# A change to a kernel

A Trainium2 kernel in raw Bass. Each change is traced through the code before it is run; then its result is given, and at the end why.

## The inputs

From the reference program:

~~~python
kernel_name = 'mk_recurrent_d2_jaxref_r8_1112e0'
~~~

The reference program's inputs, by name, type and shape:

~~~text
L0_attn_x: float32 [16, 256, 128]
L0_attn_W_qkv: float32 [384, 128]
L0_attn_W_out: float32 [128, 128]
L0_attn_b_out: float32 [128]
L0_ffn_gate_w: float32 [128, 8]
L0_ffn_w1: float32 [8, 128, 64]
L0_ffn_b1: float32 [8, 64]
L0_ffn_w2: float32 [8, 64, 128]
L0_ffn_b2: float32 [8, 128]
L1_attn_theta_K: float32 [128, 128]
L1_attn_theta_V: float32 [128, 128]
L1_attn_theta_Q: float32 [128, 128]
L1_attn_W0: float32 [128, 128]
L1_attn_b0: float32 [128]
L1_ffn_Wg: float32 [128, 8]
L1_ffn_W1: float32 [8, 128, 512]
L1_ffn_b1: float32 [8, 512]
L1_ffn_W2: float32 [8, 512, 128]
L1_ffn_b2: float32 [8, 128]
~~~

## The kernel

This version passes the check below. Parts that the changes do not touch are left out, as marked.

~~~python
from contextlib import ExitStack
import concourse.bass as bass
from concourse import mybir
F32 = mybir.dt.float32
BF16 = mybir.dt.bfloat16
I32 = mybir.dt.int32
U32 = mybir.dt.uint32
ALU = mybir.AluOpType
ACT = mybir.ActivationFunctionType
AX = mybir.AxisListType
P = 128
LN_EPS = 1e-5
ATT_EPS = 1e-6
NORM_EPS = 1e-9
LR = 0.01
RSQRT_SEED = 0x5F3759DF
EXP_FLOOR = -87.0
HUGE = float(1 << 60)
TILES = 4
LEVELS = 7
BASE = 16
FIRST = BASE.bit_length() - 1
BLOCKS = P // BASE
DIAG = BASE * (BASE + 1)
TILE_ROOM = BLOCKS * BASE * (P + 1)
NEWTON = 3
HALVES = 2
UNIT = HALVES * P
RING = 4
ROW = P + 2
COL_ID, COL_W = P, P + 1
CHOICES = 2
ENDS = ((0, 1), (1, 3), (3, 5), (5, 7), (7, 8))
ENDS_PE = (3, 4)
STORES = (0, 1, 2, 5, 6, 3, 4, 7)
YBUFS = 4
SLOT = P // TILES
PARTS = 3
XBUFS = 5
HALF = P // 2
GATES_LAG = 2
FIRST_IDLE = 12
IDLE = 2
WIDE = (0, 1, 6, 7)
FIRST_X = 2
ROOTS_TO = {0: 1, 1: 3, 3: 8}
ORDER = (
# ... lines 48 to 96 left out
def two_block_kernel(nc, x, W_qkv, W_out, b_out, gate_w, w1_0, b1_0, w2_0, b2_0,
                     theta_K, theta_V, theta_Q, W0, b0, Wg, W1, b1, W2, b2, out):
    seqs, seq_len, D = x.shape
    E = gate_w.shape[1]
    HID0 = E * w1_0.shape[2]
    F = W1.shape[2]
    assert D == P and seq_len == 2 * P
    n_tiles = seqs * seq_len // P
    groups = n_tiles // TILES
    J0 = HID0 // P
    JF = F // P
    HT = E * JF
    tokens = n_tiles * P
    REGION = tokens + UNIT
    MIN_UNITS = 3
    FIRST_UNITS = 1
    FIRST_ALL = FIRST_UNITS * E
    FILLINGS = 2 + RING
    GROUP_SENDS = 16 * CHOICES * TILES
    GW = TILES * P
    RATE = 2.0 * LR / D
    x_rows = x.rearrange("s (h p) d -> p (s h) d", p=P)
    out_rows = out.rearrange("s (h p) d -> p (s h) d", p=P)
    routed = nc.dram_tensor("routed", (E * REGION, ROW), F32, kind="Internal").ap()
    results = nc.dram_tensor("results", (CHOICES * tokens + (FILLINGS + YBUFS) * UNIT, D), F32, kind="Internal").ap()
    n_room = nc.dram_tensor("n_room", (TILES, TILE_ROOM), F32, kind="Internal").ap()
    inv_room = nc.dram_tensor("inv_room", (2, TILES, TILE_ROOM), F32, kind="Internal").ap()
    def whole_rows(room):
        return room[..., 0:P * P]
    def diagonal_blocks(room):
        return (room.rearrange("t (b x) -> (t b) x", b=BLOCKS)[:, 0:BASE * P]
                .rearrange("n (r c) -> n r c", c=P)[:, :, 0:BASE])
    ctx = ExitStack()
    with ctx:
        def sb(name, shape, dt=F32):
            return ctx.enter_context(nc.sbuf_tensor(name, shape, dt))
        def banks(name):
            return ctx.enter_context(nc.psum_tensor(name, [P, 2, 512], F32))
        def sem(name):
            return ctx.enter_context(nc.semaphore(name))
        x_all = sb("x_all", [P, n_tiles, D])
        w1_all = sb("w1_all", [P, E, F])
# ... lines 139 to 160 left out
        ident = sb("ident", [P, P])
# ... lines 162 to 165 left out
        before = sb("before", [P, P], BF16)
        ones_b = sb("ones_b", [P, P], BF16)
        region0 = sb("region0", [P, E])
# ... lines 169 to 190 left out
        GT = 2 * TILES
# ... lines 192 to 212 left out
        filled = sb("filled", [P, E])
        send = [sb(f"send{i}", [P, CHOICES, TILES, ROW]) for i in range(2)]
        cnt_f = sb("cnt_f", [1, E])
        cnt_i = sb("cnt_i", [1, E], I32)
        units_i = sb("units_i", [1, E], I32)
        bound_f = sb("bound_f", [1, E + 1])
        table = sb("table", [1, 2 * E + 2], I32)
        kT = sb("kT", [P, GW])
        qT = sb("qT", [P, GW])
        nT = [sb(f"nT_{i}", [P, TILES, P]) for i in range(2)]
        qkT = [sb(f"qkT_{i}", [P, TILES, P]) for i in range(2)]
        crossT = [sb(f"crossT_{i}", [P, TILES, P]) for i in range(2)]
        inv = [sb(f"inv_{i}", [P, 2, TILES, P]) for i in range(2)]
        xinvT, xinv = ([m[:, k, :, :] for m in inv] for k in range(2))
# ... lines 227 to 240 left out
        y_to = sb("y_to", [P, YBUFS, HALVES], U32)
        spare = sb("spare", [P, YBUFS, HALVES], I32)
        silu_first = sb("silu_first", [P, 1])
        y_wt = sb("y_wt", [P, HALVES])
        def mix1(first, end):
            return w1_all[:, first:end, :].rearrange("p g (t d) -> p (g t) d", d=D)
        res_lower = [w1_all[:, g, :].rearrange("p (a d) -> p a d", d=D) for g in range(groups - 1)] + [nT[0][:, :, :]]
        res_higher = [w2_all[:, g * TILES:(g + 1) * TILES, :] for g in range(groups)]
        psA, psB, psC, psD = (banks(n) for n in ("psA", "psB", "psC", "psD"))
        def rank_bank(g):
            return (psC[:, 1, GW - (TILES + 1) * E:GW] if g == groups - 1 else psA[:, 1, P:P + (TILES + 1) * E])
        def sum_ps_of(g):
            return (psD, psA, psB, psC)[g // 2][:, g % 2, :]
        def tiles(ps, n=TILES):
            return ps.rearrange("p (t d) -> p t d", d=P)[:, 0:n, :]
        def pairs(ps):
            return ps[:, :, :].rearrange("p b (t d) -> p b t d", t=2)
        def by_pair(m):
            return m.rearrange("p (b t) d -> p b t d", b=2)
# ... lines 260 to 275 left out
        apart = sem("apart")
        table_ready = sem("table_ready")
        fill_in = sem("fill_in")
        prefilled = sem("prefilled")
        inv_zeroed = sem("inv_zeroed")
        n_out = sem("n_out")
        n_base_in = sem("n_base_in")
        inv_out = sem("inv_out")
        inv_in = sem("inv_in")
        all_landed = sem("all_landed")
        lower_in = [sem(f"lower_in{g}") for g in range(groups)]
        res_in = [sem(f"res_in{g}") for g in range(groups)]
        S = {n: sem(n) for n in (
            "roots0_ready", "roots1_ready", "xn0_ready", "xt0_ps", "xt0_ready", "v0_ps", "v0_ready", "lg0_read", "k0_ps", "k0_ready", "q0_ps",
            "q0_ready", "d_ready", "th_ready", "tanh_ready", "sel0_ready", "selb_ready", "tok_ready", "weights_ready",
            "kv0_ps", "kv0_ready", "selT_ps", "selT_ready", "att_ps", "z0_ready", "s0_raw", "s0_ready",
            "hid0_ps", "hg0_ready", "y0_ps", "gg0_ready", "silu0_ready", "x1_ready", "xn1_ready",
# ... lines 293 to 307 left out
            "hid_ps",
            "gelu_ready",
            "h1_free",
            "yb_ready",
            "yw_ready",
            *(f"y_sent{i}" for i in range(YBUFS)),
            "out_ps",
            "y_landed",
            "sum_ps", "mix_ready", "silu1_ready", "x2_ready", "x3_ps", "x3_ready", "x_out",
        )}
        SEEDED = {"y_landed": YBUFS, "unit_in": 1, "ring_free": RING, "h1_free": JF,
                  "gelu_ready": JF, "yw_ready": HALVES}
        def wait_on(eng, name, value):
            eng.wait_ge(S[name], value + SEEDED.get(name, 0))
        def blocks(m, lv, odd):
            return m.rearrange("p t (n a b) -> p t n a b", a=2, b=1 << lv)[:, :, :, odd, :]
        def halves(ps, lv, odd, g):
            if g in WIDE:
                return blocks(tiles(ps), lv, odd)
            return packed(ps, lv)
        def packed(ps, lv):
            return ps[:, 0:TILES * HALF].rearrange("p (t n b) -> p t n b", t=TILES, b=1 << lv)
        assert J0 == 4 and BASE == 16 and LEVELS == 7 and E == 8
        def gate_tiles(p):
            first = 0 if p < groups else TILES
            return slice(first, GT if p >= GATES_LAG else TILES)
        def first_pass(eng, work, unit_work):
            for entry in ORDER:
                g, step = entry.split(" ", 1)
                if g == "U":
                    what, *k = step.split()
                    unit_work(what, *map(int, k))
                else:
                    work(step, int(g))
        def resid_banks(g):
            return psD if g < FIRST_X else psC if g == groups - 1 else psB
        MAX_UNITS = (CHOICES * tokens) // UNIT + MIN_UNITS * E
        def unit_bounds(eng, first=0, last=E + 1):
            eng.wait_ge(table_ready, 1)
            return [eng.value_load(table[0:1, e:e + 1], min_val=FIRST_ALL, max_val=MAX_UNITS)
                    for e in range(first, last)]
        def other_units(eng, bounds, hid, out, between=lambda: None):
            for e in range(E):
                hid(bounds[e], e)
                out(bounds[e] - 1, e - 1 if e else E - 1, e)
                with eng.Fori(bounds[e] + 1, bounds[e + 1]) as u:
                    hid(u, e)
                    out(u - 1, e, e)
            between()
            out(bounds[E] - 1, E - 1, None)
        block = ctx.enter_context(nc.Block())
        @block.sync
        def _(sp):
            sp.dma_start(x_all[:, 0:TILES, :], x_rows[:, 0:TILES, :]).then_inc(x_in[0], 16)
            for n, w in ((NAT_Q, W_qkv[0:D, :]), (NAT_K, W_qkv[D:2 * D, :]),
                         (NAT_V, W_qkv[2 * D:3 * D, :]), (NAT_OUT, W_out),
# ... lines 364 to 389 left out
            def load_unit(u, row):
                wait_on(sp, "unit_in", u * 16)
                sp.sem_inc(apart, 1)
                wait_on(sp, "ring_free", u - RING + 1)
                sp.dma_start(ring[:, bass.ds(u % RING, 1), :, :].rearrange("p r a d -> p (r a) d"),
                             routed[bass.ds(row, UNIT), :].rearrange("(a p) d -> p a d", p=P)
                             ).then_inc(S["unit_in"], 16)
            def work(step, g):
# ... lines 398 to 405 left out
                elif step == "diag":
# ... lines 407 to 417 left out
                    elif g == 3:
                        sp.dma_start(b2_all[:, :, :].rearrange("p e d -> p (e d)"),
                                     b2.rearrange("(a e) d -> a (e d)", a=1).broadcast_to([P, E * D])).then_inc(w_l1, 16)
                elif step == "base":
                    if g == 0:
# ... lines 423 to 438 left out
            def unit_work(what, k=0):
                if what == "fill":
                    sp.wait_ge(table_ready, 1)
                    for e in range(E):
                        free = sp.value_load(table[0:1, E + 1 + e:E + 2 + e], min_val=e * REGION,
                                             max_val=e * REGION + tokens)
                        sp.dma_start(routed[bass.ds(free, UNIT), :].rearrange("(a p) d -> p a d", p=P),
                                     fill[:, e % 2, :, :]).then_inc(fill_in, 16)
                elif what == "load":
                    if k == 0:
                        wait_on(sp, "rows_landed", groups - 1)
                        sp.sem_inc(apart, 1)
                    load_unit(k, k % E * REGION + k // E * UNIT)
# ... lines 452 to 456 left out
            for e in range(E):
                with sp.Fori(bounds[e], bounds[e + 1]) as u:
                    load_unit(u, nc.s_assert_within((u - bounds[e] + FIRST_UNITS) * UNIT + e * REGION,
                                                    e * REGION, e * REGION + tokens))
            wait_on(sp, "unit_in", bounds[E] * 16)
            sp.sem_inc(apart, 1)
            sp.sem_inc(S["unit_in"], 2 * 16)
            def load_results(c, to, signal):
                for g in range(groups):
                    at = c * tokens + g * GW
                    sp.dma_start(to[g], results[at:at + GW, :].rearrange("(p t) d -> p t d", t=TILES)
                                 ).then_inc(signal[g], 16)
            wait_on(sp, "y_landed", bounds[E - 1])
            load_results(0, res_lower, lower_in)
            sp.wait_ge(all_landed, 1)
            load_results(1, res_higher, res_in)
            by_dve = 0
            for g in STORES:
                if g in ENDS_PE:
                    sp.wait_ge(S["x3_ready"], ENDS_PE.index(g) + 1)
                else:
                    by_dve += 1
                    sp.wait_ge(S["x2_ready"], by_dve)
                sp.dma_start(out_rows[:, g * TILES:(g + 1) * TILES, :],
                             x_all[:, g * TILES:(g + 1) * TILES, :]).then_inc(S["x_out"], 16)
            sp.wait_ge(S["x_out"], 16 * groups)
        @block.gpsimd
        def _(pool):
            done = [0]
            def ordered(ins):
                ins.then_inc(pool_order, 1)
                done[0] += 1
                pool.wait_ge(pool_order, done[0])
# ... lines 490 to 556 left out
            pool.sem_inc(S["y_landed"], SEEDED["y_landed"])
            def work(step, g):
                par = g % 2
                def ready(*names):
                    for n in names:
                        wait_on(pool, n, g + 1)
                    pool.sem_inc(apart, 1)
# ... lines 564 to 570 left out
                elif step.startswith("send"):
# ... lines 572 to 578 left out
                    for c in range(CHOICES):
                        pool.indirect_dma_start(
                            routed[:, :], bass.IndirectOffsetOnAxis(ap=slot[par][:, c, t:t + 1], axis=0),
                            send[par][:, c, t, :], None).then_inc(S["rows_sent"], 16)
            def send_results(u, buf):
                for a in range(HALVES):
                    wait_on(pool, "yw_ready", u * HALVES + a + 1)
                    pool.sem_inc(apart, 1)
                    pool.indirect_dma_start(
                        results[:, :], bass.IndirectOffsetOnAxis(ap=y_to[:, buf, a:a + 1], axis=0),
                        yw[:, buf, a, :], None).then_inc(S[f"y_sent{buf}"], 16)
                if not (isinstance(u, int) and u == 0):
                    pool.wait_ge(S[f"y_sent{(buf - 1) % YBUFS}"], (u - buf + (YBUFS if buf else 0)) * (16 * HALVES // YBUFS))
                    pool.sem_inc(S["y_landed"], 1)
            def unit_work(what, k=0):
                if what == "sent":
                    pool.wait_ge(S["rows_sent"], groups * GROUP_SENDS)
                    pool.sem_inc(S["rows_landed"], 1)
                elif what == "out":
                    send_results(k, k % YBUFS)
# ... lines 599 to 602 left out
                                         max_val=MAX_UNITS + YBUFS - 1)
            assert FIRST_ALL % YBUFS == 0
            with pool.Fori(FIRST_ALL, rounds_end, YBUFS) as u:
                for buf in range(YBUFS):
                    send_results(u + buf if buf else u, buf)
            pool.wait_ge(S[f"y_sent{YBUFS - 1}"], rounds_end * (16 * HALVES // YBUFS))
            pool.sem_inc(all_landed, 1)
        def load_small(act):
            act.dma_start(b1_nat[0:HT, :], b1.rearrange("e (j p) -> (e j) p", p=P)).then_inc(w_nat, 16)
            act.dma_start(b1_nat[HT:HT + J0, :], b1_0.rearrange("e h -> (e h)")
                          .rearrange("(j p) -> j p", p=P)).then_inc(w_nat, 16)
            act.dma_start(wv_gate0[:, D:], gate_w).then_inc(w_gates, 16)
            act.dma_start(res_gate1[:, D:], Wg).then_inc(w_gates, 16)
        @block.tensor
        def _(pe):
            mm = nc.tensor.matmul
            tr = nc.tensor.transpose
            def idle_products(n, to=psC[:, 1, 0:P]):
                for _ in range(n):
                    mm(to, ident[:, :], ident[:, :], start=True, stop=True)
# ... lines 623 to 631 left out
            tr(psD[:, 1, 3 * P:3 * P + HT + J0], b1_nat[:, :],
               ident[0:HT + J0, 0:HT + J0]).then_inc(prep_ps, 1)
            pe.sem_inc(S["h1_free"], SEEDED["h1_free"])
            def col(t):
                return slice(t * P, (t + 1) * P)
            def work(step, g):
                def ready(name, per=1, k=1):
                    wait_on(pe, name, g * per + k)
# ... lines 640 to 643 left out
                elif step == "wv":
                    pe.wait_ge(prep_sb, 1)
                    mm(psB[:, 0, 0:P], nat[:, NAT_V, :], woutT, start=True, stop=True).then_inc(prep_ps, 1)
                elif step == "weights":
                    pe.wait_ge(prep_sb, 3)
                    mm(psC[:, 0, 0:P], nat[:, NAT_TQ, :], w0T, start=True, stop=True)
                    mm(psB[:, 1, 0:P], nat[:, NAT_TK, :], w0T, start=True, stop=True).then_inc(prep_ps, 1)
                elif step == "xt0":
                    ready("xn0_ready")
# ... lines 653 to 880 left out
            def turn(u):
                pe.wait_ge(S["xu_ready"], u + 1)
                for a in range(HALVES):
                    last = tr(psB[:, 0, col(a)], xu[:, a, :], ident[:, :])
                last.then_inc(S["xuT_ps"], 1)
            def hid(u, e):
                pe.wait_ge(S["xuT_ready"], u + 1)
                for j in range(JF):
                    if j % 2 == 0:
                        wait_on(pe, "gelu_ready", (u - 1) * JF + j + 2)
                    last = mm(psA[:, j // 2, (j % 2) * UNIT:(j % 2 + 1) * UNIT],
                              w1_all[:, e, j * P:(j + 1) * P], xuT[:, :], start=True, stop=True)
                    if j % 2:
                        last.then_inc(S["hid_ps"], 1)
                turn(u + 1)
            def out(u, f, e):
                wait_on(pe, "yw_ready", u * HALVES)
                if e is None:
                    for a in range(HALVES):
                        for k in range(JF):
                            if a == 0:
                                wait_on(pe, "gelu_ready", u * JF + k + 1)
                            last = mm(psC[:, a, 0:D], h1T[:, k, a * P:(a + 1) * P],
                                      w2_all[:, f * JF + k, :], start=(k == 0), stop=(k == JF - 1))
                            if a == HALVES - 1:
                                last.then_inc(S["h1_free"], 1)
                        if a == 0:
                            last.then_inc(S["out_ps"], 1)
                    return
                for k in range(JF):
                    wait_on(pe, "gelu_ready", u * JF + k + 1)
                    for a in range(HALVES):
                        last = mm(psC[:, a, 0:D], h1T[:, k, a * P:(a + 1) * P],
                                  w2_all[:, f * JF + k, :], start=(k == 0), stop=(k == JF - 1))
                        if a == 0 and k == JF - 1:
                            last.then_inc(S["out_ps"], 1)
                    last.then_inc(S["h1_free"], 1)
            def first_out(u):
                wait_on(pe, "yw_ready", u * HALVES)
                for a in range(HALVES):
                    for k in range(JF):
                        if a == 0:
                            wait_on(pe, "gelu_ready", u * JF + k + 1)
                        last = mm(psB[:, 1, col(a)], h1T[:, k, a * P:(a + 1) * P],
                                  w2_all[:, u % E * JF + k, :], start=(k == 0), stop=(k == JF - 1))
                        if a == HALVES - 1:
                            last.then_inc(S["h1_free"], 1)
                    if a == 0:
                        last.then_inc(S["out_ps"], 1)
            def unit_work(what, k=0):
                if what == "first":
                    pe.wait_ge(w_l1, 16 * 3)
                    wait_on(pe, "s0_raw", groups)
                    wait_on(pe, "gg0_ready", groups)
                    wait_on(pe, "res_ready", groups - 1)
                    wait_on(pe, "lg1_read", groups - 1)
                    wait_on(pe, "rank_read", groups - 1)
                    turn(0)
                elif what == "hid":
                    load_bounds(BOUNDS_BY[k])
                    hid(k, k % E)
                elif what == "out":
                    first_out(k)
            bounds = []
            BOUNDS_BY = [min(max(2 * (k - 3), 0) + (k == FIRST_ALL - 1), E + 1) for k in range(FIRST_ALL)]
            def load_bounds(upto):
                if len(bounds) < upto:
                    bounds.extend(unit_bounds(pe, len(bounds), upto))
            first_pass(pe, work, unit_work)
            def lower(g):
                pe.wait_ge(lower_in[g], 16)
                if g == 0:
                    wait_on(pe, "s1_ready", groups)
                elif g == 4:
                    pe.wait_ge(S["xuT_ready"], bounds[E] + 1)
                elif g == 6:
                    wait_on(pe, "yw_ready", bounds[E] * HALVES)
                mm(sum_ps_of(g), ident[:, :], res_lower[g], start=True, stop=False)
            other_units(pe, bounds, hid, out, lambda: lower(0))
            for g in range(1, groups):
                lower(g)
            for g in range(groups):
                pe.wait_ge(res_in[g], 16)
                mm(sum_ps_of(g), ident[:, :], res_higher[g], start=False, stop=True).then_inc(S["sum_ps"], 1)
            for n, g in enumerate(ENDS_PE):
                pe.wait_ge(S["silu1_ready"], n + 1)
                mm(sum_ps_of(n), ident[:, :], x_all[:, g * TILES:(g + 1) * TILES, :], start=True, stop=False)
            for n, g in enumerate(ENDS_PE):
                pe.wait_ge(S["mix_ready"], g + 1)
                mm(sum_ps_of(n), ident[:, :], w1_all[:, g, :], start=False, stop=True).then_inc(S["x3_ps"], 1)
        @block.scalar
        def _(act):
            load_small(act)
            f = nc.scalar.activation
            act.sem_inc(S["gelu_ready"], SEEDED["gelu_ready"])
            def normalise(to, g, rstd, shift, first, signal):
                for t in range(TILES):
                    last = f(to[:, t, 0:D], x_all[:, g * TILES + t, :], ACT.Identity,
                             scale=rstd[:, first + t:first + t + 1], bias=shift[:, first + t:first + t + 1])
                last.then_inc(S[signal], 1)
            def work(step, g):
                par = g % 2
                def ready(name, per=1, k=1):
                    wait_on(act, name, g * per + k)
                if step == "wout":
                    act.wait_ge(prep_ps, 1)
                    f(wT[:, 0:4, :], tiles(psD[:, 0, :]), ACT.Copy).then_inc(prep_sb, 1)
                elif step == "wv":
                    act.wait_ge(prep_ps, 3)
                    f(wv_gate0[:, 0:D], psB[:, 0, 0:P], ACT.Copy).then_inc(prep_sb, 1)
                elif step == "weights":
                    f(wT[:, 4:7, :], tiles(psD[:, 1, :], 3), ACT.Copy)
                    f(b1T[:, :], psD[:, 1, 3 * P:3 * P + HT + J0], ACT.Copy).then_inc(prep_sb, 1)
                    act.wait_ge(prep_ps, 4)
                    f(m_out[:, :], psC[:, 0, 0:P], ACT.Copy).then_inc(prep_sb, 1)
                elif step == "cb0":
                    act.wait_ge(w_small, 16 * 2)
                    f(cb0[:, :], bias_rows[:, 1, :], ACT.Copy, scale=RATE).then_inc(prep_sb, 1)
                elif step == "ln0":
                    wait_on(act, "roots0_ready", 1 + sum(n <= g for n in ROOTS_TO if n))
                    if g:
                        wait_on(act, "xt0_ps", g)
                    normalise(xn, g, rstd0, shift0, g * TILES, "xn0_ready")
                elif step == "norm1":
                    ready("roots1_ready")
                    if g >= 2:
                        wait_on(act, "rows_landed", g - 1)
                    normalise(send[par][:, 0], g, rstd1, shift1, 0, "xn1_ready")
                elif step == "xt0":
                    ready("xt0_ps")
                    f(xnT0[par][:, :], psA[:, 0, :], ACT.Copy).then_inc(S["xt0_ready"], 1)
                elif step == "v":
                    ready("v0_ps")
                    f(by_pair(v0[:, :, :])[:, :, :, 0:D], pairs(psA)[:, :, :, 0:D],
                      ACT.Copy).then_inc(S["v0_ready"], 1)
                elif step == "kv":
                    ready("kv0_ps")
# ... lines 1018 to 1071 left out
                elif step == f"join{LEVELS - 1}":
                    lv = LEVELS - 1
                    ready(f"join{lv}_ps")
                    f(xinvT[par][0:HALF, :, HALF:P],
                      psD[0:HALF, 1, 0:TILES * HALF].rearrange("p (t d) -> p t d", t=TILES),
                      ACT.Copy).then_inc(S[f"xinvT{lv}_ready"], 1)
                elif step.startswith("half"):
                    lv = int(step[4:])
                    ready(f"p{lv}_ps")
                    f(blocks(pn, lv, 0), halves(psD[:, 0, :], lv, 0, g),
                      ACT.Copy).then_inc(S[f"p{lv}_ready"], 1)
                elif step == "turn":
                    ready("xt_ps")
                    f(xinv[par][0:HALF, :, 0:HALF],
                      psD[0:HALF, 0, 0:TILES * HALF].rearrange("p (t d) -> p t d", t=TILES),
                      ACT.Copy).then_inc(S[f"xinv{LEVELS - 2}_ready"], 1)
                elif step == "u1":
                    ready("u1_ps")
                    f(upd[:, 0::2, :], tiles(psD[:, 0, :], 2), ACT.Copy).then_inc(S["u1_ready"], 1)
                elif step == "u2":
                    ready("u2_ps")
                    f(upd[:, 1::2, :], tiles(psD[:, 0, :], 2), ACT.Copy).then_inc(S["u2_ready"], 1)
            def turned(u):
                act.wait_ge(S["xuT_ps"], u + 1)
                f(xuT[:, :], psB[:, 0, 0:UNIT], ACT.Copy).then_inc(S["xuT_ready"], 1)
            def gelus(u, e):
                for j in range(JF):
                    n = e * JF + j
                    if j % 2 == 0:
                        act.wait_ge(S["hid_ps"], u * (JF // 2) + j // 2 + 1)
                    wait_on(act, "h1_free", (u - 1) * JF + j + 1)
                    f(h1T[:, j, :], psA[:, j // 2, (j % 2) * UNIT:(j % 2 + 1) * UNIT], ACT.Gelu,
                      bias=b1T[:, n:n + 1]).then_inc(S["gelu_ready"], 1)
            def out(u, f, e):
                if e is not None:
                    gelus(u + 1, e)
            def unit_work(what, k=0):
                if what == "first":
                    turned(0)
                elif what == "hid":
                    turned(k + 1)
                elif what == "gelu":
                    gelus(0, 0)
                elif what == "out":
                    gelus(k + 1, (k + 1) % E)
                    if k > FIRST_ALL // 2 - 1:
                        bounds.extend(unit_bounds(act, len(bounds), len(bounds) + (E + 1) // 3))
            bounds = []
            first_pass(act, work, unit_work)
            other_units(act, bounds, lambda u, e: turned(u + 1), out)
            f(silu_first[:, :], b1T[:, 0:1], ACT.Silu)
            for g in range(groups):
                act.wait_ge(S["sum_ps"], g + 1)
                f(w1_all[:, g, :], sum_ps_of(g), ACT.Silu).then_inc(S["silu1_ready"], 1)
            for n, g in enumerate(ENDS_PE):
                act.wait_ge(S["x3_ps"], n + 1)
                f(x_all[:, g * TILES:(g + 1) * TILES, :], tiles(sum_ps_of(n)), ACT.Copy).then_inc(S["x3_ready"], 1)
        @block.vector
        def _(dve):
            v = nc.vector
            counted = [0]
            def link(ins):
                ins.then_inc(dve_order, 1)
                counted[0] += 1
                dve.wait_ge(dve_order, counted[0])
            def wait_apart(value, *signals):
                for s in signals:
                    dve.wait_ge(S[s], value)
                dve.sem_inc(apart, 1)
            def weight_products():
                dve.wait_ge(prep_ps, 4)
                dve.wait_ge(prep_sb, 3)
                dve.sem_inc(apart, 1)
                v.tensor_tensor(res_gate1[:, 0:D], tvT, psB[:, 1, 0:P], ALU.subtract).then_inc(prep_dve, 1)
                dve.wait_ge(prep_dve, 1)
                v.tensor_scalar(res_gate1[:, 0:D], res_gate1[:, 0:D], RATE, None, ALU.mult).then_inc(prep_dve, 1)
                dve.sem_inc(S["ring_free"], SEEDED["ring_free"])
                dve.sem_inc(S["yw_ready"], SEEDED["yw_ready"])
                v.tensor_copy(filled[:, :], region0[:, :]).then_inc(prep_dve, 1)
                dve.wait_ge(prep_dve, 3)
            def split_b2():
# ... lines 1153 to 1170 left out
            def moments(stats, mv, first, n, x_first):
                for t in range(n):
                    last = v.bn_stats(stats[:, first + t, :], x_all[:, x_first + t:x_first + t + 1, :])
                link(last)
                for t in range(n):
                    last = v.bn_aggr(mv[:, first + t, :], stats[:, first + t, :])
                link(last)
            def inverse_roots(rstd, shift, mv, first, n, signal):
                ts = slice(first, first + n)
                r, a, ve, sd = rstd[:, ts], nt_a[:, 0:n], var_e[:, 0:n], seed[:, 0:n]
                link(v.tensor_scalar(ve, mv[:, ts, 1], LN_EPS, None, ALU.add))
                link(v.tensor_scalar(sd, ve.bitcast(I32), 1, None, ALU.logical_shift_right))
                link(v.tensor_scalar(r.bitcast(I32), sd, -1.0, float(RSQRT_SEED), ALU.mult, ALU.add))
                for _ in range(NEWTON):
                    link(v.scalar_tensor_tensor(a, r, -0.5, r, ALU.mult, ALU.mult))
                    link(v.tensor_tensor(a, a, ve, ALU.mult))
                    link(v.scalar_tensor_tensor(r, a, 1.5, r, ALU.add, ALU.mult))
                v.scalar_tensor_tensor(shift[:, ts], mv[:, ts, 0], -1.0, r, ALU.mult,
                                       ALU.mult).then_inc(S[signal], 1)
            def shifted(lg, ts, signal):
                m = max_lg[:, ts]
                link(v.tensor_reduce(m, lg, AX.X, ALU.max))
                v.tensor_tensor(by_pair(d_lg[:, ts, :]), lg,
                                by_pair(m.unsqueeze(2)).broadcast_to([P, 2, 2, E]),
                                ALU.subtract).then_inc(S[signal], 1)
            def within(m, size, row, col, rows, cols):
                at = row * BASE + col
                return (m.rearrange("n (i x) -> n i x", x=size * (BASE + 1))[:, :, at:at + rows * BASE]
                        .rearrange("n i (r c) -> n i r c", c=BASE)[:, :, :, 0:cols])
# ... lines 1200 to 1226 left out
            def work(step, g):
                par = g % 2
                group = slice(g * TILES, (g + 1) * TILES)
                def ready(name, per=1, k=1):
                    wait_on(dve, name, g * per + k)
                def four(m):
                    return m.unsqueeze(1).broadcast_to([P, TILES, P])
                def odd_mask(lv):
                    return blocks(four(mask_lv[:, lv - FIRST, :].bitcast(I32)), lv, 1)
                def gates_of(m):
                    return m[:, gate_tiles(g)]
                def each(m, n=E):
                    return m.unsqueeze(2).broadcast_to([P, m.shape[1], n])
                def twice(m):
                    return m.unsqueeze(1).broadcast_to([P, CHOICES, *m.shape[1:]])
# ... lines 1242 to 1350 left out
                elif step == "resid":
# ... lines 1352 to 1354 left out
                    v.tensor_tensor(by_pair(res[g % XBUFS][:, :, :]), pairs(resid_banks(g))[:, :, :, 0:D],
                                    by_pair(four(cb0[:, :])), ALU.subtract).then_inc(S["res_ready"], 1)
                elif step == "slots":
                    if g + GATES_LAG < groups:
# ... lines 1359 to 1365 left out
                    v.tensor_tensor(filled[:, :], filled[:, :], rank_ps[:, TILES * E:],
                                    ALU.add).then_inc(S["rank_read"], 1)
                    ready("rank_read")
                    link(v.tensor_tensor(pick[:, :, c], choice[:, :, c], twice(place[:, :, :]), ALU.mult))
                    link(v.tensor_reduce(slot_f[:, :, :], pick[:, :, c], AX.X, ALU.add))
                    v.tensor_copy(slot[par][:, :, :], slot_f[:, :, :]).then_inc(S["slots_ready"], 1)
                    if g == groups - 2:
                        link(v.scalar_tensor_tensor(filled[:, :], region0[:, :], float(FIRST_UNITS * UNIT),
                                                    filled[:, :], ALU.add, ALU.max))
                    if g == groups - 1:
                        make_table()
                elif step == "gram_n":
                    if g == 0:
# ... lines 1379 to 1411 left out
            def make_table():
# ... lines 1413 to 1421 left out
                                         cnt_f[:, e:e + 1], ALU.add))
                link(v.tensor_scalar(units_i[:, 0:1], bound_f[:, E:E + 1], float(YBUFS - 1), None, ALU.add))
                v.tensor_scalar(table[:, 2 * E + 1:2 * E + 2], units_i[:, 0:1], YBUFS.bit_length() - 1,
                                YBUFS.bit_length() - 1, ALU.logical_shift_right, ALU.logical_shift_left)
                v.tensor_copy(table[:, E + 1:2 * E + 1], filled[0:1, :])
                v.tensor_copy(table[:, 0:E + 1], bound_f[:, :]).then_inc(table_ready, 1)
            def take(u):
                wait_on(dve, "unit_in", u * 16 + 16)
                v.tensor_scalar(xu[:, :, :],
                                ring[:, bass.ds(u % RING, 1), :, 0:D].rearrange("p r a d -> p (r a) d"),
                                1.0, None, ALU.mult).then_inc(S["xu_ready"], 1)
            def take_ahead(u):
                dve.wait_ge(S["xuT_ps"], u + 2)
                take(u + 2)
            def results_of(u, f, ps, one_bank=False):
                wait_on(dve, "yw_ready", u * HALVES)
                wait_on(dve, "y_landed", u - YBUFS + 1)
                at = ring[:, bass.ds(u % RING, 1), :, :]
                mine = bass.ds(u % YBUFS, 1)
                v.tensor_scalar(y_to[:, mine, :].rearrange("p r a -> p (r a)").unsqueeze(2),
                                at[:, :, :, COL_ID:COL_ID + 1].bitcast(I32)
                                .rearrange("p r a d -> p (r a) d"), 0.0, None, ALU.add)
                v.tensor_scalar(y_wt[:, :].unsqueeze(2), at[:, :, :, COL_W:COL_W + 1]
                                .rearrange("p r a d -> p (r a) d"), 1.0, None,
                                ALU.mult).then_inc(S["ring_free"], 1)
                wait_on(dve, "ring_free", u + 1)
                for a in range(HALVES):
                    last = v.tensor_scalar(yb[:, a, :], b2_all[:, f, :], y_wt[:, a:a + 1], None, ALU.mult)
                last.then_inc(S["yb_ready"], 1)
                wait_on(dve, "yb_ready", u + 1)
                for a in range(HALVES):
                    if a == 0 and not one_bank:
                        wait_on(dve, "out_ps", u + 1)
                    else:
                        wait_on(dve, "h1_free", (u + 1) * JF)
                    v.scalar_tensor_tensor(yw[:, mine, a, :], ps[:, a:a + 1, :], y_wt[:, a:a + 1], yb[:, a:a + 1, :],
                                           ALU.mult, ALU.add).then_inc(S["yw_ready"], 1)
            def unit_work(what, k=0):
                if what == "first":
                    take(0)
                    dve.wait_ge(S["xuT_ps"], 1)
                    take(1)
                elif what == "hid":
                    take_ahead(k)
                elif what == "out":
                    results_of(k, k % E, tiles(psB[:, 1, :], HALVES), True)
                    if k > FIRST_ALL // 2 - 1:
                        bounds.extend(unit_bounds(dve, len(bounds), len(bounds) + (E + 1) // 3))
            bounds = []
            first_pass(dve, work, unit_work)
            other_units(dve, bounds, lambda u, e: take_ahead(u), lambda u, f, e: results_of(u, f, psC[:, :, 0:D]))
            wait_on(dve, "yw_ready", bounds[E] * HALVES)
            for n in range(YBUFS - 1):
                wait_on(dve, "y_landed", bounds[E] + n - YBUFS + 1)
                mine = bass.ds((bounds[E] + n) % YBUFS, 1)
                v.tensor_scalar(y_to[:, mine, :].rearrange("p r a -> p (r a)").unsqueeze(2),
                                spare[:, mine, :].rearrange("p r a -> p (r a)").unsqueeze(2), 0.0, None,
                                ALU.add).then_inc(S["yw_ready"], HALVES)
            def finish(first, end):
                ts = slice(first * TILES, end * TILES)
                m = mix1(first, end)
                dve.wait_ge(S["silu1_ready"], end)
                v.tensor_tensor(m, s1[:, ts, :], m, ALU.mult).then_inc(S["mix_ready"], end - first)
                if first not in ENDS_PE:
                    dve.wait_ge(S["mix_ready"], end)
                    v.tensor_tensor(x_all[:, ts, :], x_all[:, ts, :], m, ALU.add).then_inc(S["x2_ready"], end - first)
            dve.wait_ge(S["s1_ready"], groups)
            for first, end in ENDS:
                finish(first, end)
_INS = ['L0_attn_x', 'L0_attn_W_qkv', 'L0_attn_W_out', 'L0_attn_b_out', 'L0_ffn_gate_w', 'L0_ffn_w1',
        'L0_ffn_b1', 'L0_ffn_w2', 'L0_ffn_b2', 'L1_attn_theta_K', 'L1_attn_theta_V',
        'L1_attn_theta_Q', 'L1_attn_W0', 'L1_attn_b0', 'L1_ffn_Wg', 'L1_ffn_W1', 'L1_ffn_b1',
        'L1_ffn_W2', 'L1_ffn_b2']
_OUTS = [((16, 256, 128), 'float32')]
def kernel(**inputs):
    import numpy as _np
# ... lines 1498 to 1502 left out
    for name in _INS:
        a = _np.ascontiguousarray(inputs[name])
        arrays[f"in_{name}_dram"] = a
        args.append(nc.dram_tensor(f"in_{name}_dram", a.shape, _mybir.dt.from_np(a.dtype), kind="ExternalInput").ap())
    for i, (shape, dtype) in enumerate(_OUTS):
        dt = _mybir.dt.from_np(_np.dtype(dtype))
        args.append(nc.dram_tensor(f"out_{i}_dram", shape, dt, kind="ExternalOutput").ap())
# ... lines 1510 to 1514 left out
~~~

## The check

Each version is built for the chip and then run in the instruction-level simulator with its race detector on. The run must end, and the outputs must be finite and agree with the reference within bounds. A version can fail by a data race, a semaphore race, a deadlock, NaN or inf, wrong values, a read of memory that it has not written, or a refusal by the build. The simulator fills memory that was never written with NaN and refuses most reads of bytes that still belong to an earlier tile.

## Change 1, to the kernel above

~~~diff
--- before.py
+++ after.py
@@ -30,9 +30,7 @@
 ROW = P + 2
 COL_ID, COL_W = P, P + 1
 CHOICES = 2
-ENDS = ((0, 1), (1, 3), (3, 5), (5, 7), (7, 8))
-ENDS_PE = (3, 4)
-STORES = (0, 1, 2, 5, 6, 3, 4, 7)
+ENDS = ((0, 1), (1, 2), (2, 4), (4, 6), (6, 7), (7, 8))
 YBUFS = 4
 SLOT = P // TILES
 PARTS = 3
@@ -217,6 +215,10 @@
         units_i = sb("units_i", [1, E], I32)
         bound_f = sb("bound_f", [1, E + 1])
         table = sb("table", [1, 2 * E + 2], I32)
+        held = sb("held", [1, groups - 1, 2])
+        held_i = sb("held_i", [1, groups - 1, 2], I32)
+        reach_f = sb("reach_f", [1, groups - 1, 2])
+        reach = sb("reach", [1, (groups - 1) * 2], I32)
         kT = sb("kT", [P, GW])
         qT = sb("qT", [P, GW])
         nT = [sb(f"nT_{i}", [P, TILES, P]) for i in range(2)]
@@ -250,7 +252,7 @@
         def rank_bank(g):
             return (psC[:, 1, GW - (TILES + 1) * E:GW] if g == groups - 1 else psA[:, 1, P:P + (TILES + 1) * E])
         def sum_ps_of(g):
-            return (psD, psA, psB, psC)[g // 2][:, g % 2, :]
+            return (psD, psA, psB, psC)[(g - 1) // 2][:, (g - 1) % 2, :]
         def tiles(ps, n=TILES):
             return ps.rearrange("p (t d) -> p t d", d=P)[:, 0:n, :]
         def pairs(ps):
@@ -283,6 +285,9 @@
         inv_out = sem("inv_out")
         inv_in = sem("inv_in")
         all_landed = sem("all_landed")
+        half_ps = sem("half_ps")
+        reach_ready = sem("reach_ready")
+        sum_sb = sem("sum_sb")
         lower_in = [sem(f"lower_in{g}") for g in range(groups)]
         res_in = [sem(f"res_in{g}") for g in range(groups)]
         S = {n: sem(n) for n in (
@@ -311,9 +316,8 @@
             "yb_ready",
             "yw_ready",
             *(f"y_sent{i}" for i in range(YBUFS)),
-            "out_ps",
             "y_landed",
-            "sum_ps", "mix_ready", "silu1_ready", "x2_ready", "x3_ps", "x3_ready", "x_out",
+            "sum_ps", "mix_ready", "silu1_ready", "x2_ready", "x_out",
         )}
         SEEDED = {"y_landed": YBUFS, "unit_in": 1, "ring_free": RING, "h1_free": JF,
                   "gelu_ready": JF, "yw_ready": HALVES}
@@ -461,22 +465,32 @@
             wait_on(sp, "unit_in", bounds[E] * 16)
             sp.sem_inc(apart, 1)
             sp.sem_inc(S["unit_in"], 2 * 16)
-            def load_results(c, to, signal):
-                for g in range(groups):
-                    at = c * tokens + g * GW
-                    sp.dma_start(to[g], results[at:at + GW, :].rearrange("(p t) d -> p t d", t=TILES)
-                                 ).then_inc(signal[g], 16)
+            def load_results(c, g, to, signal):
+                at = c * tokens + g * GW
+                sp.dma_start(to[g], results[at:at + GW, :].rearrange("(p t) d -> p t d", t=TILES)
+                             ).then_inc(signal[g], 16)
+            def units_for(g, c):
+                return sp.value_load(reach[0:1, 2 * g + c:2 * g + c + 1], min_val=FIRST_ALL, max_val=MAX_UNITS)
+            sp.wait_ge(reach_ready, 1)
+            for g in range(groups - 2):
+                wait_on(sp, "y_landed", units_for(g, 0))
+                sp.sem_inc(apart, 1)
+                load_results(0, g, res_lower, lower_in)
+            wait_on(sp, "y_landed", units_for(0, 1))
+            sp.sem_inc(apart, 1)
+            load_results(1, 0, res_higher, res_in)
             wait_on(sp, "y_landed", bounds[E - 1])
-            load_results(0, res_lower, lower_in)
+            sp.sem_inc(apart, 1)
+            for g in range(groups - 2, groups):
+                load_results(0, g, res_lower, lower_in)
+            for g in range(1, groups - 1):
+                wait_on(sp, "y_landed", units_for(g, 1))
+                sp.sem_inc(apart, 1)
+                load_results(1, g, res_higher, res_in)
             sp.wait_ge(all_landed, 1)
-            load_results(1, res_higher, res_in)
-            by_dve = 0
-            for g in STORES:
-                if g in ENDS_PE:
-                    sp.wait_ge(S["x3_ready"], ENDS_PE.index(g) + 1)
-                else:
-                    by_dve += 1
-                    sp.wait_ge(S["x2_ready"], by_dve)
+            load_results(1, groups - 1, res_higher, res_in)
+            for g in range(groups):
+                sp.wait_ge(S["x2_ready"], g + 1)
                 sp.dma_start(out_rows[:, g * TILES:(g + 1) * TILES, :],
                              x_all[:, g * TILES:(g + 1) * TILES, :]).then_inc(S["x_out"], 16)
             sp.wait_ge(S["x_out"], 16 * groups)
@@ -905,15 +919,13 @@
                             if a == HALVES - 1:
                                 last.then_inc(S["h1_free"], 1)
                         if a == 0:
-                            last.then_inc(S["out_ps"], 1)
+                            last.then_inc(half_ps, 1)
                     return
                 for k in range(JF):
                     wait_on(pe, "gelu_ready", u * JF + k + 1)
                     for a in range(HALVES):
                         last = mm(psC[:, a, 0:D], h1T[:, k, a * P:(a + 1) * P],
                                   w2_all[:, f * JF + k, :], start=(k == 0), stop=(k == JF - 1))
-                        if a == 0 and k == JF - 1:
-                            last.then_inc(S["out_ps"], 1)
                     last.then_inc(S["h1_free"], 1)
             def first_out(u):
                 wait_on(pe, "yw_ready", u * HALVES)
@@ -925,8 +937,6 @@
                                   w2_all[:, u % E * JF + k, :], start=(k == 0), stop=(k == JF - 1))
                         if a == HALVES - 1:
                             last.then_inc(S["h1_free"], 1)
-                    if a == 0:
-                        last.then_inc(S["out_ps"], 1)
             def unit_work(what, k=0):
                 if what == "first":
                     pe.wait_ge(w_l1, 16 * 3)
@@ -949,25 +959,19 @@
             first_pass(pe, work, unit_work)
             def lower(g):
                 pe.wait_ge(lower_in[g], 16)
-                if g == 0:
+                if g == 1:
                     wait_on(pe, "s1_ready", groups)
-                elif g == 4:
+                elif g == 5:
                     pe.wait_ge(S["xuT_ready"], bounds[E] + 1)
-                elif g == 6:
+                elif g == 7:
                     wait_on(pe, "yw_ready", bounds[E] * HALVES)
                 mm(sum_ps_of(g), ident[:, :], res_lower[g], start=True, stop=False)
-            other_units(pe, bounds, hid, out, lambda: lower(0))
+            other_units(pe, bounds, hid, out, lambda: lower(1))
+            for g in range(2, groups):
+                lower(g)
             for g in range(1, groups):
-                lower(g)
-            for g in range(groups):
                 pe.wait_ge(res_in[g], 16)
                 mm(sum_ps_of(g), ident[:, :], res_higher[g], start=False, stop=True).then_inc(S["sum_ps"], 1)
-            for n, g in enumerate(ENDS_PE):
-                pe.wait_ge(S["silu1_ready"], n + 1)
-                mm(sum_ps_of(n), ident[:, :], x_all[:, g * TILES:(g + 1) * TILES, :], start=True, stop=False)
-            for n, g in enumerate(ENDS_PE):
-                pe.wait_ge(S["mix_ready"], g + 1)
-                mm(sum_ps_of(n), ident[:, :], w1_all[:, g, :], start=False, stop=True).then_inc(S["x3_ps"], 1)
         @block.scalar
         def _(act):
             load_small(act)
@@ -1120,12 +1124,11 @@
             first_pass(act, work, unit_work)
             other_units(act, bounds, lambda u, e: turned(u + 1), out)
             f(silu_first[:, :], b1T[:, 0:1], ACT.Silu)
-            for g in range(groups):
-                act.wait_ge(S["sum_ps"], g + 1)
+            act.wait_ge(sum_sb, 1)
+            f(mix1(0, 1), mix1(0, 1), ACT.Silu).then_inc(S["silu1_ready"], 1)
+            for g in range(1, groups):
+                act.wait_ge(S["sum_ps"], g)
                 f(w1_all[:, g, :], sum_ps_of(g), ACT.Silu).then_inc(S["silu1_ready"], 1)
-            for n, g in enumerate(ENDS_PE):
-                act.wait_ge(S["x3_ps"], n + 1)
-                f(x_all[:, g * TILES:(g + 1) * TILES, :], tiles(sum_ps_of(n)), ACT.Copy).then_inc(S["x3_ready"], 1)
         @block.vector
         def _(dve):
             v = nc.vector
@@ -1369,6 +1372,8 @@
                     link(v.tensor_tensor(pick[:, :, c], choice[:, :, c], twice(place[:, :, :]), ALU.mult))
                     link(v.tensor_reduce(slot_f[:, :, :], pick[:, :, c], AX.X, ALU.add))
                     v.tensor_copy(slot[par][:, :, :], slot_f[:, :, :]).then_inc(S["slots_ready"], 1)
+                    if g < groups - 1:
+                        link(v.tensor_copy(held[:, g, :], filled[0:1, E - 2:E]))
                     if g == groups - 2:
                         link(v.scalar_tensor_tensor(filled[:, :], region0[:, :], float(FIRST_UNITS * UNIT),
                                                     filled[:, :], ALU.add, ALU.max))
@@ -1425,6 +1430,16 @@
                                 YBUFS.bit_length() - 1, ALU.logical_shift_right, ALU.logical_shift_left)
                 v.tensor_copy(table[:, E + 1:2 * E + 1], filled[0:1, :])
                 v.tensor_copy(table[:, 0:E + 1], bound_f[:, :]).then_inc(table_ready, 1)
+                def per_group(m):
+                    return m.unsqueeze(1).broadcast_to([1, groups - 1, 2])
+                link(v.tensor_tensor(reach_f[:, :, :], held[:, :, :], per_group(region0[0:1, E - 2:E]), ALU.subtract))
+                link(v.tensor_scalar(held_i[:, :, :], reach_f[:, :, :], float(UNIT - 1), None, ALU.add))
+                link(v.tensor_scalar(held_i[:, :, :], held_i[:, :, :], UNIT.bit_length() - 1, None,
+                                     ALU.logical_shift_right))
+                link(v.tensor_scalar(reach_f[:, :, :], held_i[:, :, :], float(FIRST_UNITS), -float(FIRST_UNITS),
+                                     ALU.max, ALU.add))
+                v.tensor_tensor(reach[:, :].rearrange("a (p e) -> a p e", e=2), reach_f[:, :, :],
+                                per_group(bound_f[:, E - 2:E]), ALU.add).then_inc(reach_ready, 1)
             def take(u):
                 wait_on(dve, "unit_in", u * 16 + 16)
                 v.tensor_scalar(xu[:, :, :],
@@ -1433,7 +1448,7 @@
             def take_ahead(u):
                 dve.wait_ge(S["xuT_ps"], u + 2)
                 take(u + 2)
-            def results_of(u, f, ps, one_bank=False):
+            def results_of(u, f, ps, by_halves=False):
                 wait_on(dve, "yw_ready", u * HALVES)
                 wait_on(dve, "y_landed", u - YBUFS + 1)
                 at = ring[:, bass.ds(u % RING, 1), :, :]
@@ -1450,8 +1465,8 @@
                 last.then_inc(S["yb_ready"], 1)
                 wait_on(dve, "yb_ready", u + 1)
                 for a in range(HALVES):
-                    if a == 0 and not one_bank:
-                        wait_on(dve, "out_ps", u + 1)
+                    if a == 0 and by_halves:
+                        dve.wait_ge(half_ps, 1)
                     else:
                         wait_on(dve, "h1_free", (u + 1) * JF)
                     v.scalar_tensor_tensor(yw[:, mine, a, :], ps[:, a:a + 1, :], y_wt[:, a:a + 1], yb[:, a:a + 1, :],
@@ -1464,30 +1479,36 @@
                 elif what == "hid":
                     take_ahead(k)
                 elif what == "out":
-                    results_of(k, k % E, tiles(psB[:, 1, :], HALVES), True)
+                    results_of(k, k % E, tiles(psB[:, 1, :], HALVES))
                     if k > FIRST_ALL // 2 - 1:
                         bounds.extend(unit_bounds(dve, len(bounds), len(bounds) + (E + 1) // 3))
             bounds = []
             first_pass(dve, work, unit_work)
-            other_units(dve, bounds, lambda u, e: take_ahead(u), lambda u, f, e: results_of(u, f, psC[:, :, 0:D]))
-            wait_on(dve, "yw_ready", bounds[E] * HALVES)
-            for n in range(YBUFS - 1):
-                wait_on(dve, "y_landed", bounds[E] + n - YBUFS + 1)
-                mine = bass.ds((bounds[E] + n) % YBUFS, 1)
-                v.tensor_scalar(y_to[:, mine, :].rearrange("p r a -> p (r a)").unsqueeze(2),
-                                spare[:, mine, :].rearrange("p r a -> p (r a)").unsqueeze(2), 0.0, None,
-                                ALU.add).then_inc(S["yw_ready"], HALVES)
+            other_units(dve, bounds, lambda u, e: take_ahead(u),
+                        lambda u, f, e: results_of(u, f, psC[:, :, 0:D], e is None))
+            def spare_places():
+                wait_on(dve, "yw_ready", bounds[E] * HALVES)
+                for n in range(YBUFS - 1):
+                    wait_on(dve, "y_landed", bounds[E] + n - YBUFS + 1)
+                    mine = bass.ds((bounds[E] + n) % YBUFS, 1)
+                    v.tensor_scalar(y_to[:, mine, :].rearrange("p r a -> p (r a)").unsqueeze(2),
+                                    spare[:, mine, :].rearrange("p r a -> p (r a)").unsqueeze(2), 0.0, None,
+                                    ALU.add).then_inc(S["yw_ready"], HALVES)
+            dve.wait_ge(lower_in[0], 16)
+            dve.wait_ge(res_in[0], 16)
+            v.tensor_tensor(mix1(0, 1), mix1(0, 1), res_higher[0], ALU.add).then_inc(sum_sb, 1)
             def finish(first, end):
                 ts = slice(first * TILES, end * TILES)
                 m = mix1(first, end)
                 dve.wait_ge(S["silu1_ready"], end)
                 v.tensor_tensor(m, s1[:, ts, :], m, ALU.mult).then_inc(S["mix_ready"], end - first)
-                if first not in ENDS_PE:
-                    dve.wait_ge(S["mix_ready"], end)
-                    v.tensor_tensor(x_all[:, ts, :], x_all[:, ts, :], m, ALU.add).then_inc(S["x2_ready"], end - first)
+                dve.wait_ge(S["mix_ready"], end)
+                v.tensor_tensor(x_all[:, ts, :], x_all[:, ts, :], m, ALU.add).then_inc(S["x2_ready"], end - first)
             dve.wait_ge(S["s1_ready"], groups)
             for first, end in ENDS:
                 finish(first, end)
+                if first == 0:
+                    spare_places()
 _INS = ['L0_attn_x', 'L0_attn_W_qkv', 'L0_attn_W_out', 'L0_attn_b_out', 'L0_ffn_gate_w', 'L0_ffn_w1',
         'L0_ffn_b1', 'L0_ffn_w2', 'L0_ffn_b2', 'L1_attn_theta_K', 'L1_attn_theta_V',
         'L1_attn_theta_Q', 'L1_attn_W0', 'L1_attn_b0', 'L1_ffn_Wg', 'L1_ffn_W1', 'L1_ffn_b1',
~~~

### Trace

1. Hunks in order.
- Constants: `ENDS` becomes six spans; `ENDS_PE` and `STORES` go.
- `held`, `held_i`, `reach_f`, `reach` are added, each one partition wide with 14 four-byte elements.
- `sum_ps_of` is shifted by one group.
- Semaphores `half_ps`, `reach_ready`, `sum_sb` are added; `out_ps`, `x3_ps`, `x3_ready` go.
- sync: result loads wait per group on `reach`; stores go in order 0..7.
- tensor: `out_ps` increments go, `half_ps` only in the last `out`; group 0 leaves the PSUM sums; the x3 products go.
- scalar: group 0 takes Silu in place in `w1_all`; the x3 copies go.
- vector: `held` copy in "slots"; `reach` in `make_table`; waits in `results_of`; `spare_places` moved after `finish(0, 1)`; a group 0 add.

2. Spans and stores. (0,1),(1,2),(2,4),(4,6),(6,7),(7,8) cover eight groups once. `x2_ready` reaches 1,2,4,6,7,8, and sync waits `g + 1`, so each store follows its add. With the x3 path removed, every span now does the x_all add on the vector engine after its own `mix_ready` wait. Order is complete here.

3. Who writes `held`? `held[:, g, :]` takes `filled[0:1, 6:8]` for g = 0..6, after `ready("rank_read")`, so group g is already added. It is linked before the `ALU.max` at g = 6 rewrites `filled`. Subtracting `region0` gives experts 6 and 7's counts through group g. All 14 elements are written before `make_table` reads them at g = 7.

4. The arithmetic. With count 300: +255 is 555, shifted by 8 gives 2; max with 1, minus 1 gives 1; plus `bound_f[7]` gives bounds[7]+1. With count 0 it gives bounds[7]. Each dependent step is linked, the last increments `reach_ready`, and sync waits for it before `value_load`. Part of `make_table` is left out; the bound writes inside it cannot be inspected. The printed operands are SBUF int32 or fp32, legal for the vector engine.

5. Meaning of `y_landed`. Unit 0 adds nothing; unit u adds one after the pool saw unit u-1 land. A count n beyond the seed of 4 therefore means units 0..n-1 landed. Expert 7's unit k (k at least 1) has index bounds[7]+k-1, so two units need bounds[7]+1 landings. The formula matches, and lower choices stop at expert 6 because the higher choice is a larger expert. Reads of `results` for group g follow all scatter writes of its rows.

6. Do the early loads overwrite weights still in use? For g = 0..6 `res_lower[g]` is `w1_all[:, g, :]`. For g = 0..5 the wait is at least bounds[6], which means experts 0..5 have landed. g = 6 waits bounds[7]. `res_higher[0..6]` overlays experts 0..6's w2 and waits at least bounds[7]; g = 7 waits `all_landed`. Each destination's expert is finished, so no overlap appears.

7. PSUM banks. Group 1 is psD 0, 2 psD 1, 3 and 4 psA, 5 and 6 psB, 7 psC 0. The `s1_ready` wait moved to 1, `xuT_ready` to 5 and the final `yw_ready` to 7, the first users of psD, psB and psC. psA is free after the last `out` waits for every `gelu_ready`. The Trainium skill's warning about two engines in one bank is answered by these waits.

8. `half_ps`. Ordinary units now wait `h1_free` at (u+1)*4 plus seed 4, after both halves' last products. The final `out` computes half 0 in psC bank 0, raises `half_ps`, then writes bank 1. The vector engine reads bank 0 at `half_ps` and bank 1 at `h1_free`. Only one increment and one wait on `half_ps` exist, and each half has its own bank, read only after that half's signal, so no bank is shared at once.

9. Group 0. The vector engine waits `lower_in[0]` and `res_in[0]`, adds in place, raises `sum_sb`; scalar waits it, then raises `silu1_ready` to 1. For g = 1 scalar waits `sum_ps` 1, the first increment. Both operands are [128, 4, 128] starting at partition 0. Consistent.

10. Can the moved `spare_places` starve group 0? Before it the pool reaches at most bounds[8]-1 landings. `lower_in[0]` needs at most bounds[7]; `res_in[0]` needs bounds[7], or bounds[7]+1 if over 256 of group 0's 512 tokens chose expert 7. `other_units` calls `hid(bounds[e], e)` for every expert, so at least one extra unit each exists, and `MIN_UNITS = 3` points to two. An ordinary draw averages 128 tokens there, one unit, so this closes.

11. `lower(1)` runs before the last `out`. It needs `reach` for groups 0 and 1 with choice 0, at most bounds[7]; the replaced `lower(0)` waited for exactly bounds[7]. No stricter.

12. Later sync waits: `units_for(g, 1)` for g = 1..6. Can it equal bounds[8]? Yes, if group 6 already reaches expert 7's last unit: with 1000 rows in all and 875 through group 6, both are 4 units. Then bounds[8] landings are asked for. `y_landed` reaches bounds[8] only when a spare unit of index bounds[8] is sent. The pool stops at `rounds_end`, bounds[8] rounded up to a multiple of 4. With bounds[8] = 36 there is no spare, the pool ends at 35, raises `all_landed`, and sync would wait for ever. With 37 a spare lifts it.

13. Does this arise for the drawn data? It needs both bounds[8] divisible by 4 and group 7 opening no new unit in expert 7. Unit totals sit near 36 (8192/256 plus about half a unit per expert), so neither condition is remote, yet each holds on perhaps half the draws. The routing counts are not printed.

14. Weighing. Ordering, banks, weight overlays and reach arithmetic close. The riskiest new access is the higher-choice load for group 6 at `wait_on(sp, "y_landed", units_for(g, 1))`; its data order holds, but its liveness rests on counts. A hang is possible on some draws and not certain; the forecast is a pass, with deadlock as the main alternative.

Verdict before the run: it passes the check (chance of passing: 66 in 100).

### Result

The version deadlocked.

~~~text
DeadlockException: Deadlock detected!
simulate(): machine quiescent with 19 timeline(s) still parked — deadlock:
  The program has branches, so an instruction said to be still to come may never run.
  Core 0: SP is stuck at I-1014 (EventSemaphore, just before kernel.py:470): y_landed (Sem240) is 39 and must be >= 40. Everything found on this core that adds to it has run; PL I-1718 (EventSemaphore, just after kernel.py:601) is the last in program order.
  Core 0: ACT is stuck at I-5691 (Activation, kernel.py:1131): sum_ps (Sem
~~~

## Trying a fix

Step 12 found this. SP's missing 40 is seed 4 plus `units_for(g, 1)` = 36, the unit total; 39 is the seed plus 35 increments. ACT's line is cut after `sum_ps`. The pool must also count its final landing, already awaited before `all_landed`; clamping `reach` would read rows too early.

~~~diff
--- before.py
+++ after.py
@@ -621,4 +621,5 @@
                     send_results(u + buf if buf else u, buf)
             pool.wait_ge(S[f"y_sent{YBUFS - 1}"], rounds_end * (16 * HALVES // YBUFS))
+            pool.sem_inc(S["y_landed"], 1)
             pool.sem_inc(all_landed, 1)
         def load_small(act):
~~~

After the final `y_sent` wait, units 0 to `rounds_end` - 1 have landed, so one more increment keeps the meaning of `y_landed` and brings it to 40 here. It follows every counted increment on the same engine, so no semaphore race should arise. `reach` never exceeds `bounds[E]`, hence never `rounds_end`. The remaining risk is a fault in the later group loads or the tail that the deadlock hid; a pass is likelier. Chance of passing: 88 in 100.

The patched version passed the check.

The run confirms that the one added increment lets this draw finish with correct values; the patched version was not run on a chip. It cures the deadlock and gives up nothing of the change. "`reach` never exceeds `bounds[E]`" rests partly on left-out bound writes, so it is likely, not shown. `spare_places()` after `finish(0, 1)` puts the spare units behind group 0's loads; it would need mending if expert 7 could have exactly two units. No run tested that hunk alone.

## Why change 1 failed

The deciding rule is that a wait for a count needs an increment that can still come; it follows from the code and the message. In `send_results` a landing is counted only by the next unit's send, so without a spare unit the last landing showed in `all_landed` alone.

A chip would hang too (not run); the Trainium skill's page on debugging hangs names unsatisfiable semaphore waits as a cause. In the original kernel, sync waited on `y_landed` only up to `bounds[E - 1]`, and used `all_landed` for choice 1.

The trace in hindsight. Step 12 found the fault. Steps 13 and 14 then set it aside as depending on the draw.

Step 13's own estimate of unit totals "near 36" already sits on a multiple of 4. It put each condition at "perhaps half the draws"; over evenly spread totals the multiple-of-4 condition alone would be about a quarter, so the figure was unsupported. The counts are not printed, but the code showed that nothing covered the case: `sp.wait_ge(all_landed, 1)` stood only before the last load, after the waits that could need it.

Step 10 also closed on an average. If group 0 sent over 256 rows to expert 7 and that expert had exactly two units, `res_in[0]` would need `bounds[8]` landings, which no pool send before `spare_places` can signal. When spares exist, the patched version keeps that narrow circle, unless the partly left-out bound writes enforce `MIN_UNITS = 3`, to which step 10 pointed: with three units the case cannot arise. The data that passed did not meet it.

To carry over. When a change replaces an all-done signal with waits on a running count, compare the largest value a wait can ask for with the last increment that can come without that wait, at every total, including those where padding adds no spare trip.
